# Rescheduling the routing steps on the Vector engine, with query stacking, casting and the expert-row matmul moved to match

A Trainium2 kernel in raw Bass, reviewed for correctness before it was run.

## The reference

~~~python
import numpy as np
import jax
import jax.numpy as jnp
def _softmax(x, axis=-1):
    return jax.nn.softmax(x, axis=axis)
def _gelu(x):
    return jax.nn.gelu(x, approximate=True)
def _silu(x):
    return jax.nn.silu(x)
def _sigmoid(x):
    return jax.nn.sigmoid(x)
def _layernorm(x, axis=-1, eps=1e-05):
    m = jnp.mean(x, axis=axis, keepdims=True)
    v = jnp.var(x, axis=axis, keepdims=True)
    return (x - m) / jnp.sqrt(v + eps)
def _scatter_add(tgt, idx, src, axis=0):
    return tgt.at[idx].add(src)
def _segment_sum(src, seg, n):
    return jax.ops.segment_sum(src, seg, n)
kernel_name = 'mk_prb_d1_jaxref_r8_b8db9f'
def setup_inputs(seed: int=0):
    np.random.seed(seed)
    _w = jnp.asarray
    def _L0_attn_setup():
        import jax, jax.numpy as jnp
        import numpy as np
        WIDTH = 256
        NUM_HEADS = 16
        HEAD_DIM = WIDTH // NUM_HEADS
        ROPE_DIMS = HEAD_DIM // 2
        WINDOW = 64
        ROPE_BASE = 10000.0
        NEG_INF = -1000000000.0
        def apply_rope(x, dims, offset=0, base=ROPE_BASE):
            L = x.shape[2]
            half = dims // 2
            pos = (offset + jnp.arange(L)).astype(x.dtype)
            inv_freq = jnp.exp(-jnp.log(jnp.asarray(base, x.dtype)) * (jnp.arange(0, dims, 2).astype(x.dtype) / dims))
            theta = pos[:, None] * inv_freq[None, :]
            cos = jnp.cos(theta)[None, None]
            sin = jnp.sin(theta)[None, None]
            x1 = x[..., :half]
            x2 = x[..., half:dims]
            rest = x[..., dims:]
            rx1 = x1 * cos - x2 * sin
            rx2 = x1 * sin + x2 * cos
            return jnp.concatenate([rx1, rx2, rest], axis=-1)
        key = jax.random.key(seed)
        ks = jax.random.split(key, 6)
        B, L, D, hd = (2, 256, WIDTH, HEAD_DIM)
        x = jax.random.normal(ks[0], (B, L, D), dtype=jnp.float32)
        Wq = jax.random.normal(ks[1], (D, D), dtype=jnp.float32) * 0.02
        Wk = jax.random.normal(ks[2], (D, hd), dtype=jnp.float32) * 0.02
        Wv = jax.random.normal(ks[3], (D, hd), dtype=jnp.float32) * 0.02
        Wo = jax.random.normal(ks[4], (D, D), dtype=jnp.float32) * 0.02
        bo = jax.random.normal(ks[5], (D,), dtype=jnp.float32) * 0.02
        return {'x': x, 'Wq': Wq, 'Wk': Wk, 'Wv': Wv, 'Wo': Wo, 'bo': bo}
    _L0_attn_in = _L0_attn_setup()
    def _L0_ffn_setup():
        import jax, jax.numpy as jnp
        import numpy as np
        B, T, D = (2, 128, 256)
        E, F, K = (64, 64, 4)
        S, HS = (2, 64 * 4)
        key = jax.random.key(seed)
        ks = jax.random.split(key, 9)
        s = 0.02
        f32 = jnp.float32
        return {'x': jax.random.normal(ks[0], (B, T, D), f32), 'router_w': jax.random.normal(ks[1], (D, E), f32) * s, 'router_bias': jnp.zeros((E,), f32), 'wg': jax.random.normal(ks[2], (E, D, F), f32) * s, 'wu': jax.random.normal(ks[3], (E, D, F), f32) * s, 'wd': jax.random.normal(ks[4], (E, F, D), f32) * s, 'swg': jax.random.normal(ks[5], (S, D, HS), f32) * s, 'swu': jax.random.normal(ks[6], (S, D, HS), f32) * s, 'swd': jax.random.normal(ks[7], (S, HS, D), f32) * s}
    _L0_ffn_in = _L0_ffn_setup()
    _d = {'L0_attn_x': _L0_attn_in['x'], 'L0_attn_Wq': _L0_attn_in['Wq'], 'L0_attn_Wk': _L0_attn_in['Wk'], 'L0_attn_Wv': _L0_attn_in['Wv'], 'L0_attn_Wo': _L0_attn_in['Wo'], 'L0_attn_bo': _L0_attn_in['bo'], 'L0_ffn_router_w': _L0_ffn_in['router_w'], 'L0_ffn_router_bias': _L0_ffn_in['router_bias'], 'L0_ffn_wg': _L0_ffn_in['wg'], 'L0_ffn_wu': _L0_ffn_in['wu'], 'L0_ffn_wd': _L0_ffn_in['wd'], 'L0_ffn_swg': _L0_ffn_in['swg'], 'L0_ffn_swu': _L0_ffn_in['swu'], 'L0_ffn_swd': _L0_ffn_in['swd']}
    _x0 = _d['L0_attn_x']
    _d['L0_attn_x'] = jax.random.normal(jax.random.fold_in(jax.random.key(seed), 1), (4, 512, 256), dtype=_x0.dtype)
    del _x0
    return _d
def reference(L0_attn_x, L0_attn_Wq, L0_attn_Wk, L0_attn_Wv, L0_attn_Wo, L0_attn_bo, L0_ffn_router_w, L0_ffn_router_bias, L0_ffn_wg, L0_ffn_wu, L0_ffn_wd, L0_ffn_swg, L0_ffn_swu, L0_ffn_swd):
    def _L0_attn_ref(x, Wq, Wk, Wv, Wo, bo):
        import jax, jax.numpy as jnp
        import numpy as np
        WIDTH = 256
        NUM_HEADS = 16
        HEAD_DIM = WIDTH // NUM_HEADS
        ROPE_DIMS = HEAD_DIM // 2
        WINDOW = 64
        ROPE_BASE = 10000.0
        NEG_INF = -1000000000.0
        def apply_rope(x, dims, offset=0, base=ROPE_BASE):
            L = x.shape[2]
            half = dims // 2
            pos = (offset + jnp.arange(L)).astype(x.dtype)
            inv_freq = jnp.exp(-jnp.log(jnp.asarray(base, x.dtype)) * (jnp.arange(0, dims, 2).astype(x.dtype) / dims))
            theta = pos[:, None] * inv_freq[None, :]
            cos = jnp.cos(theta)[None, None]
            sin = jnp.sin(theta)[None, None]
            x1 = x[..., :half]
            x2 = x[..., half:dims]
            rest = x[..., dims:]
            rx1 = x1 * cos - x2 * sin
            rx2 = x1 * sin + x2 * cos
            return jnp.concatenate([rx1, rx2, rest], axis=-1)
        B, L, D = x.shape
        H, hd = (NUM_HEADS, HEAD_DIM)
        scale = hd ** (-0.5)
        q = (x @ Wq).reshape(B, L, H, hd).transpose(0, 2, 1, 3)
        k = (x @ Wk).reshape(B, L, 1, hd).transpose(0, 2, 1, 3)
        v = (x @ Wv).reshape(B, L, 1, hd).transpose(0, 2, 1, 3)
        q = apply_rope(q, ROPE_DIMS)
        k = apply_rope(k, ROPE_DIMS)
        i = jnp.arange(L)[:, None]
        j = jnp.arange(L)[None, :]
        allowed = (i - j >= 0) & (i - j < WINDOW)
        mask = jnp.where(allowed, 0.0, NEG_INF).astype(x.dtype)
        scores = jnp.einsum('bhqd,bkd->bhqk', q, k[:, 0]) * scale
        scores = scores + mask[None, None]
        attn = jax.nn.softmax(scores, axis=-1)
        out = jnp.einsum('bhqk,bkd->bhqd', attn, v[:, 0])
        out = out.transpose(0, 2, 1, 3).reshape(B, L, D)
        return out @ Wo + bo
    def _L0_ffn_ref(x, router_w, router_bias, wg, wu, wd, swg, swu, swd):
        import jax, jax.numpy as jnp
        import numpy as np
        B, T, D = (2, 128, 256)
        E, F, K = (64, 64, 4)
        S, HS = (2, 64 * 4)
        b, t, d = x.shape
        flat = x.reshape(b * t, d)
        n = flat.shape[0]
        logits = flat @ router_w
        scores = jax.nn.softmax(logits, axis=-1)
        _, topk_idx = jax.lax.top_k(logits + router_bias, K)
        topk_scores = jnp.take_along_axis(scores, topk_idx, axis=-1)
        topk_scores = topk_scores / topk_scores.sum(axis=-1, keepdims=True)
        comb = jnp.zeros((n, E), dtype=flat.dtype).at[jnp.arange(n)[:, None], topk_idx].set(topk_scores)
        g = jax.nn.silu(jnp.einsum('nd,edf->nef', flat, wg))
        u = jnp.einsum('nd,edf->nef', flat, wu)
        routed = jnp.einsum('ne,nef,efd->nd', comb, g * u, wd)
        sg = jax.nn.silu(jnp.einsum('nd,sdh->nsh', flat, swg))
        su = jnp.einsum('nd,sdh->nsh', flat, swu)
        shared = jnp.einsum('nsh,shd->nd', sg * su, swd)
        return (routed + shared).reshape(b, t, d)
    x = L0_attn_x
    xn = _layernorm(x, axis=-1)
    x = x + _L0_attn_ref(xn, L0_attn_Wq, L0_attn_Wk, L0_attn_Wv, L0_attn_Wo, L0_attn_bo) + _L0_ffn_ref(xn, L0_ffn_router_w, L0_ffn_router_bias, L0_ffn_wg, L0_ffn_wu, L0_ffn_wd, L0_ffn_swg, L0_ffn_swu, L0_ffn_swd)
    return x
_drawn_inputs = setup_inputs
def setup_inputs(seed=0):
    import zlib
    import numpy as np
    out = dict(_drawn_inputs(seed))
    spreads = {'L0_ffn_router_bias': (0.0, 0.8)}
    factors = {'L0_attn_Wq': 8.0,
     'L0_attn_Wk': 8.0,
     'L0_attn_Wv': 3.671,
     'L0_attn_Wo': 3.648,
     'L0_attn_bo': 45.002,
     'L0_ffn_router_w': 8.0,
     'L0_ffn_wg': 8.0,
     'L0_ffn_wu': 8.0,
     'L0_ffn_wd': 8.0,
     'L0_ffn_swg': 8.0,
     'L0_ffn_swu': 8.0,
     'L0_ffn_swd': 8.0}
    for name, (base, spread) in spreads.items():
        noise = np.random.default_rng([zlib.crc32(name.encode()), seed]).standard_normal(out[name].shape)
        drawn = base * np.exp(spread * noise) if base else spread * noise
        out[name] = jnp.asarray(drawn.astype(out[name].dtype))
    for name, factor in factors.items():
        out[name] = (out[name] * factor).astype(out[name].dtype)
    return out
~~~

## The kernel before

This version passed the check below.

Parts that the change does not touch are left out, as marked.

~~~python
import itertools
from contextlib import ExitStack
import numpy as np
import concourse.bass as bass
from concourse import mybir
B, L, D = 4, 512, 256
H, HD = 16, 16
ROT = HD // 4
WINDOW = 64
ROPE_BASE = 10000.0
MASKED = -1.0e9
E, F, TOPK = 64, 64, 4
S, HS = 2, 256
P = 128
NT = B * L // P
TPB = L // P
NC = D // P
QB = P // WINDOW
NBLK = NT * TOPK + E - 1
GS = 4
NGRP = -(-NBLK // GS)
NQK = (H + 1) * HD
NPROJ = NQK + HD + E
FC = S * HS // P
QPARTS = (0, 0, 0, 1, 1, 2)
KPARTS = (0, 1, 2, 0, 1, 0)
SROWS = len(QPARTS) * HD
MROWS = 2
QROWS = 16
EDGE = QROWS - 1
NQG = P // QROWS
NEAR = WINDOW + EDGE
KROWS = SROWS + MROWS + 2 * EDGE
GT = 4
WE = 2 * NC * F
EPS = 1e-5
LIFT = 2.0 ** 14
BEYOND, TAKEN = 3.0e38, -3.0e38
def layout_constants():
# ... lines 40 to 44 left out
    f32 = {
# ... lines 46 to 48 left out
        "ends": np.tile(P * np.arange(E), (P, 1)),
        "row": P * part[:, None],
    }
    b16 = {
        "identb": np.eye(P),
        "before": (part[:, None] < part[None, :]),
        "ones": np.ones((P, P)),
        "ramp": np.tile(np.arange(P), (P, 1)),
# ... lines 57 to 59 left out
    sees = np.zeros((2 * EDGE, QROWS, 1), np.float32)
    sees[:EDGE, :, 0] = np.where(q[None, :] > r[:, None], MASKED, 0.0)
    sees[EDGE:, :, 0] = np.where(q[None, :] <= r[:, None], MASKED, 0.0)
    sees = np.tile(sees.reshape(2 * EDGE, 1, QROWS), (1, NQG * H, 1)).reshape(2 * EDGE, NQG * H * QROWS)
    edges = []
    for first in (True, False):
        e = np.zeros((2 * EDGE, NQG, P), np.float32)
        for u in range(NQG):
            lo = u % (WINDOW // QROWS) * QROWS
            e[:EDGE, u] = key[None, :] == lo + 1 + r[:, None]
            e[EDGE:, u] = key[None, :] == lo + 1 + WINDOW + r[:, None]
            none = (key <= lo) | (key >= lo + WINDOW + QROWS) | (first & (u < WINDOW // QROWS) & (key < WINDOW))
            e[:, u, none] = 0.0
# ... lines 73 to 83 left out
SEMAPHORES = (
# ... lines 85 to 88 left out
    "root normed_act xT_out logit proj_q kv_out expo q_part q_out exp aT th gT_out silu y_out "
    "stats moments var scaled rs normed biased route member totals_read rank_read slots rows "
    "q_left diag wslice shifted gate k_out k_near o_out max mpart max_out rden a_tok ah hs h y_out_dve gT_dve expert_read with_x with_bo based sum "
    "v_fill fill prep roped k_split weights down_weights "
# ... lines 93 to 109 left out
def build(nc, x, Wq, Wk, Wv, Wo, bo, router_w, router_bias, wg, wu, wd, swg, swu, swd, c32, c16, edges, w32, w16, out):
    f32, bf16, f16 = mybir.dt.float32, mybir.dt.bfloat16, mybir.dt.float16
    i32, u32 = mybir.dt.int32, mybir.dt.uint32
    ALU, ACT, AX = mybir.AluOpType, mybir.ActivationFunctionType, mybir.AxisListType
    ctx = ExitStack()
    s = {n: ctx.enter_context(nc.semaphore("s_" + n)) for n in SEMAPHORES}
    def sb(name, shape, dt=f32):
        return ctx.enter_context(nc.sbuf_tensor(name, shape, dt))
    def in_steps(v, *dims):
        return bass.AP(v.tensor, v.offset, [list(v.ap[0])] + [list(d) for d in dims])
    psum = ctx.enter_context(nc.psum_tensor("bank", [P, 8 * 512], f32))
# ... lines 121 to 133 left out
    base_d = nc.dram_tensor("base_d", (NT, P, D), f32, kind="Internal").ap()
    xs_d = nc.dram_tensor("xs_d", (NT * P * TOPK, D), f32, kind="Internal").ap()
    y_d = nc.dram_tensor("y_d", (NBLK * P, D), f32, kind="Internal").ap()
# ... lines 137 to 151 left out
    EG = 8
    GW = EG * WE
# ... lines 154 to 159 left out
    VW = 2 * HD
# ... lines 161 to 171 left out
    SCORES_AT = ar.o // D
    NQ = 3
# ... lines 174 to 199 left out
    NX, NW = 8, 4
# ... lines 201 to 205 left out
    OTHER_DOWN = NT * TOPK // GS + 1
    bo_late = xrow[2]
    dcur_late = [x[:, h * P:(h + 1) * P] for x in xrow[0:2] for h in range(2)]
    down_weights_of = lambda G: dcur_late if G >= OTHER_DOWN and (G - OTHER_DOWN) % 2 == 0 else dcur
    sg = rg.take(GS * P)
    hT = [rg.take(GS * P) for _ in range(2)]
    yb = [rg.take(GS * D).rearrange("p (j d) -> p j d", d=D) for _ in range(2)]
    picks = kN[0:MROWS * NQG, near_of(NT - TPB)]
    PICKS_AT = NT - 2
    aTb = yb[1][:, 0, :].rearrange("p (c n) -> p c n", c=NC)
    ob = [yb[1][:, 1 + i, :] for i in range(2)]
    XB = NT * TOPK
    x_half = [xall[:, c * P:] for c in range(NC)]
    wall_v = wall[:, :].rearrange("p (e n) -> p e n", n=WE)
    wdn_v = wdn[:, :].rearrange("p (e d) -> p e d", d=P)
    GN = GT * P
    af = Region(xall)
    wsh = af.take(NC * 2 * S * HS).rearrange("p (c g n f) -> p c g n f", c=NC, g=2, n=S)
    wshd = af.take(FC * D).rearrange("p (k d) -> p k d", k=FC)
    LATE_AT = af.o // D + E - 1
    acc = af.take(NT * D).rearrange("p (t d) -> p t d", t=NT)
    ACC_AT = af.o // D + E - 1
    hs = [af.take(FC * GN).rearrange("p (k n) -> p k n", k=FC) for _ in range(2)]
    th, ah = [af.take(GN) for _ in range(2)], [af.take(GN) for _ in range(2)]
    yk = wall[:, 0:NT * TOPK * D].rearrange("p (t k d) -> p t k d", t=NT, k=TOPK)
    out_t = out.rearrange("b (t p) d -> (b t) p d", p=P)
    small_bank = bank[6]
    small16 = small_bank[:, :].bitcast(bf16)
    rows = lambda w: w.rearrange("(p c) n -> p c n", c=NC)
    PER_T = QB * 2
    LOADS = {"wproj": 3 * 16, "wsh": 2 * S * 16, "wo": 4 * 16, "w": 2 * NC * 16, "wdn": 2 * 16}
    XT = lambda T: (T + 1) * PER_T
    last_fill = 1 + 2 + 2
    NHID = NT // GT * FC
    def shared_units():
        for i in range(NHID):
            yield "hidden", i
            if FC <= i < NHID - 2:
                yield "project", i - FC
        for T in range(NHID - 2 - FC, NT):
            yield "project", T
    gate_bank = lambda i: bank[(0, 1, 3)[i % 3]]
    up_bank = lambda i: bank[(4, 2, 7)[i % 3]]
    shared_bank = lambda T: bank[5 + T % 2][:, 0:D]
    FETCH_FIRST = 4
    SUM_FIRST = (10, 11, 12)
    FIRST = 10
    ROUTE = ((1, 1, 1), (1, 0, 1))
    route_at = lambda T: ROUTE[T] if T < len(ROUTE) else (0, 0, 2 - T % 2 if T < 12 else 1)
    EXPERT_ROW, EXPONENTS, BIAS_AT = 13, 4, 18
    SCATTERED_AT = lambda T: 6 if T in (NT - 4, NT - 3) else 4
    NORM = ((0,), (1,), (2, 3))
    on_act = lambda T: T % TPB >= TPB // 2
    ready = lambda T: (s["normed_act" if on_act(T) else "normed"], T // TPB * (TPB // 2) + T % (TPB // 2) + 1)
    AHEAD = (2,)
    LATE_TILES = (((3,), (), (4, 5), (6,)), ((7,), (), (), (8,))) + tuple(((), (), (), (t,)) for t in range(9, NT))
    late_tile = lambda T, i: LATE_TILES[T][i] if T < len(LATE_TILES) else ()
    proj_bank = lambda T: bank[5 if T in (4, 6) else 7]
    KVR = P
    KV_AT = 2
    kvr_of = lambda T: psum[:, KV_AT * 512 + T * KVR:KV_AT * 512 + (T + 1) * KVR]
    kvr_of_tiles = lambda lo, hi: psum[:, KV_AT * 512 + lo * KVR:KV_AT * 512 + hi * KVR].rearrange("p (t n) -> p t n", n=KVR)
    BUSY = 18
    in_group = lambda G: range(G * GS, min((G + 1) * GS, NBLK))
    up_bank_of = lambda G: bank[1 + G % 2]
    y_banks = lambda G: ((bank[3], bank[5]), (bank[6], bank[7]))[G % 2]
    turn_bank = lambda b: bank[4 * (b % 2)]
    turned = lambda b: (s["gT_dve"] if b % 2 == 0 else s["gT_out"], b // 2 + 1)
    turns_of = lambda G: [[b for b in range(4 * G + 6 + 2 * k, 4 * G + 8 + 2 * k) if b < XB] for k in range(2)]
    stack_bank = lambda T: bank[4 if T else 7]
    def tensor(pe):
        small_reader = []
        wide_reader = []
        def wide_free():
            if wide_reader:
                sem, n = wide_reader[-1]
                pe.wait_ge(sem, n)
        def small_free():
            if small_reader:
                sem, n = small_reader[-1]
                pe.wait_ge(sem, n)
        def transpose_x(T):
            b, t = divmod(T, TPB)
# ... lines 289 to 314 left out
        def project(T):
# ... lines 316 to 325 left out
            ins.then_inc(s["proj"], 1)
        def stack(T, i):
            if T == 0 and i == 0:
                pe.wait_ge(s["c16"], 16)
                pe.wait_ge(s["fill"], 1 + 2)
            if i == 0:
                pe.wait_ge(s["q_left"], 2 * T + 2)
            if T == 0 and i == 0:
                wide_free()
                wide_reader.append((s["q_out"], 2))
            if T == 1 and i == 0:
                kvr_read()
            if T or i:
# ... lines 339 to 348 left out
        def maxima(T, w):
            if w == 0:
                pe.wait_ge(s["k_near"], T + 1)
                pe.wait_ge(s["q_out"], 2 * T + 2)
            if T == 0 and w == 0:
                pe.wait_ge(s["edges"], 3 * 16)
            for e in range(2):
# ... lines 356 to 364 left out
                ins.then_inc(s["by_query"], 1)
        def place(T):
            pe.wait_ge(s["mpart"], 2 * T + 2)
            small_free()
# ... lines 369 to 376 left out
        def scores(T, w, e):
            n = PER_T * T + 2 * w + e
            if w == 0 and e == 0:
                pe.wait_ge(s[f"placed{T % 2}"], (T // 2 + 1) * MROWS * 16)
            if n == 0:
# ... lines 382 to 389 left out
        def last_scores(w):
            T = NT - 1
# ... lines 392 to 545 left out
        def down(G):
# ... lines 547 to 556 left out
            for i in in_group(G):
                j = i % GS
                for half, o in enumerate(y_banks(G)):
                    rows64 = slice(half * F, (half + 1) * F)
                    ins = pe.matmul(o[:, j * P:(j + 1) * P], hT[G % 2][rows64, j * P:(j + 1) * P],
                                    down_weights_of(G)[j][rows64, :],
                                    start=True, stop=True)
                    if i == in_group(G).stop - 1:
                        ins.then_inc(s["down"], 1)
        busy()
        for T in range(NT):
            transpose_x(T)
            if T >= 1:
                keys_and_logits(T - 1)
            if T in (2, 4):
                project(T // 2 - 1)
            if T == 12:
                stack(0, 0)
            if T == 13:
                stack_k(0)
            if T == 14:
                stack(0, 1)
        keys_and_logits(NT - 1)
        for t in AHEAD:
            project(t)
        stack_k(1)
        for T in range(NT):
            maxima(T, 0)
            for t in late_tile(T, 0):
                project(t)
            if T + 1 < NT:
                stack(T + 1, 0)
            for t in late_tile(T, 1):
                project(t)
            if T > 1:
                tokens(T - 2)
            maxima(T, 1)
            for t in late_tile(T, 2):
                project(t)
            if T == 0:
                totals()
                for i in range(2):
                    rank(i)
            if T:
                scores(T - 1, 0, 0)
                scores(T - 1, 0, 1)
            if T + 1 < NT:
                stack(T + 1, 1)
            if T > 1:
                attention(T - 2)
            if T:
                scores(T - 1, 1, 0)
                scores(T - 1, 1, 1)
            for t in late_tile(T, 3):
                project(t)
            place(T)
            if 0 < T < NT - 1:
                weigh(T - 1, 0)
            if T + 2 < NT:
                stack_k(T + 2)
            if 0 < T < NT - 1:
                weigh(T - 1, 1)
            if T == EXPERT_ROW:
                expert_row()
            if 1 < T < NT - 1:
                project_out(T - 2)
        weigh(NT - 2, 0)
        last_scores(0)
        last_maxima(0)
        weigh(NT - 2, 1)
        project_out(NT - 3)
        turns(0, 2)
        last_scores(1)
        last_maxima(1)
        tokens(NT - 2)
        weigh(NT - 1, 0)
        turns(2, 4)
        weigh(NT - 1, 1)
        attention(NT - 2)
        turns(4, 6)
# ... lines 637 to 667 left out
    def scalar(act):
        act.dma_start(cf[:, :], c32).then_inc(s["c32"], 16)
        act.dma_start(wproj[:, :, NQK + HD:], rows(router_w)).then_inc(s["router"], 16)
        def root(n):
            ts = slice(NORM[n][0] * TPB, (NORM[n][-1] + 1) * TPB)
            act.wait_ge(s["var"], n + 1)
            act.activation(newt[:, ts], var[:, ts], ACT.Sqrt).then_inc(s["root"], 1)
        def normalize(T):
            b, t = divmod(T, TPB)
# ... lines 677 to 687 left out
        def copy_kv(b):
            ts = slice(b * TPB, (b + 1) * TPB)
            act.wait_ge(s["kvr"], ts.stop)
            act.activation(qkv[:, ts, H * HD:NQK + HD], kvr_of_tiles(ts.start, ts.stop)[:, :, 0:2 * HD], ACT.Copy,
                           scale=0.5).then_inc(s["kv_out"], 1)
        def copy_logits(i):
            act.wait_ge(s["biased"], i + 1)
            act.activation(logit[:, 8 * i:8 * i + 8, :], kvr_of_tiles(8 * i, 8 * i + 8)[:, :, 2 * HD:2 * HD + E],
                           ACT.Copy).then_inc(s["logit"], 1)
        def cast(T, part):
            q, qt = qk[:, T, 0:H, :], qtok[T % 2]
            n, first = QPARTS.count(part), QPARTS.index(part)
# ... lines 700 to 706 left out
            act.activation(qt[:, :, first:first + n, :], source.unsqueeze(2).to_broadcast([P, H, n, HD]),
                           ACT.Copy).then_inc(s["q_part"], 1)
        def stack(T, i):
            act.wait_ge(s["q_T"], 2 * T + i + 1)
            if T >= NQ and i == 0:
                act.wait_ge(s["by_key"], XT(T - NQ))
            o = stack_bank(T)[:, :].bitcast(bf16).rearrange("p (h n) -> p h n", n=P)
            act.activation(qS[0:SROWS + MROWS, T % NQ, :, 8 * i:8 * i + 8, :].rearrange("p u h q -> p h u q"),
                           o[0:SROWS + MROWS].rearrange("p h (u q) -> p h u q", u=NQG), ACT.Copy).then_inc(s["q_out"], 1)
        def scores(T, w, e):
            n = QB * T + w
            if n >= 2 and e == 0:
                act.wait_ge(s["weighted"], n - 1)
            act.wait_ge(s["by_key"], 2 * n + e + 1)
# ... lines 721 to 750 left out
        def silu(G):
            n = len(in_group(G)) * P
            act.wait_ge(s["up"], in_group(G).stop)
            if G:
                act.wait_ge(s["h"], G)
            act.activation(sg[0:F, 0:n], up_bank_of(G)[0:F, 0:n], ACT.Silu).then_inc(s["silu"], 1)
        def copy_y(G):
            n = len(in_group(G))
            act.wait_ge(s["down"], 2 * (G + 1))
            if G == 1:
# ... lines 761 to 772 left out
        for T in range(NT):
            if T in (5, 9, 13):
                copy_kv(T // TPB - 1)
            if T in (3, 5):
                copy_q(T // 2 - 1)
            copy_xT(T)
            if T == 2:
                root(1)
            if T == 3:
                normalize(6)
                normalize(7)
            if T == 7:
                root(2)
                normalize(10)
                normalize(11)
            if T in (9, 10):
                normalize(T + 5)
            if T == 5:
                cast(0, 0)
            if T == 8:
                cast(0, 1)
            if T == 12:
                cast(1, 0)
            if T == 13:
                stack(0, 0)
            if T == 14:
                cast(1, 1)
            if T == 15:
                stack(0, 1)
        copy_kv(B - 1)
        copy_logits(0)
        copy_q(AHEAD[0])
        copy_logits(1)
        for T in range(NT):
            for t in late_tile(T, 0):
                copy_q(t)
            if T + 2 < NT:
                cast(T + 2, 0)
            if T + 1 < NT:
                stack(T + 1, 0)
            for t in late_tile(T, 1):
                copy_q(t)
            if T + 2 < NT:
                cast(T + 2, 1)
            for t in late_tile(T, 2):
                copy_q(t)
            if T:
                scores(T - 1, 0, 0)
                scores(T - 1, 0, 1)
            if T > 1:
                attention(T - 2)
            if T:
                scores(T - 1, 1, 0)
                scores(T - 1, 1, 1)
            for t in late_tile(T, 3):
                copy_q(t)
            if T + 1 < NT:
                stack(T + 1, 1)
            if T == 0:
                act.wait_ge(s["c32"], 16)
                act.activation(unread[:, :], ident[:, 0:1], ACT.Exp)
            if T == EXPONENTS:
                exponents()
        scores(NT - 1, 0, 0)
        scores(NT - 1, 0, 1)
        turn(1)
        scores(NT - 1, 1, 0)
        scores(NT - 1, 1, 1)
        turn(3)
        attention(NT - 2)
        turn(5)
        act.activation(unread[:, :], ident[:, 0:1], ACT.Silu)
        turn(7)
        silu(0)
        attention(NT - 1)
        turn(9)
        for G in range(1, NGRP + 1):
            if G == NGRP - 1:
                copy_y(G - 1)
            if G < NGRP:
                silu(G)
            for b in turns_of(G)[0][1:]:
                turn(b)
            if G != NGRP - 1:
                copy_y(G - 1)
            for b in turns_of(G)[1][1:]:
                turn(b)
            if G == NGRP - 1:
                act.activation(unread[:, :], ident[:, 0:1], ACT.Tanh)
        shared()
    def vector(dve):
        rs_n = [0]
        def rs(ins):
# ... lines 866 to 876 left out
        def variance(n):
            ts = slice(NORM[n][0] * TPB, (NORM[n][-1] + 1) * TPB)
            dve.wait_ge(s["moments"], ts.stop)
            dve.tensor_scalar(var[:, ts], mv[:, ts, 1], EPS, None, ALU.add).then_inc(s["var"], 1)
        def scale(n):
            ts = slice(NORM[n][0] * TPB, (NORM[n][-1] + 1) * TPB)
            dve.wait_ge(s["root"], n + 1)
            rs(dve.reciprocal(rstd[:, ts], newt[:, ts]))
            rs(dve.tensor_tensor(newt[:, ts], rstd[:, ts], rstd[:, ts], ALU.mult))
            rs(dve.tensor_tensor(newt[:, ts], newt[:, ts], var[:, ts], ALU.mult))
            rs(dve.tensor_scalar(newt[:, ts], newt[:, ts], -0.5, 1.5, ALU.mult, ALU.add))
            dve.tensor_tensor(rstd[:, ts], rstd[:, ts], newt[:, ts], ALU.mult).then_inc(s["scaled"], 1)
            dve.wait_ge(s["scaled"], 2 * n + 1)
            dve.scalar_tensor_tensor(newt[:, ts], mv[:, ts, 0], -1.0, rstd[:, ts], ALU.mult, ALU.mult).then_inc(s["scaled"], 1)
        def normalize(b, n):
            dve.wait_ge(s["scaled"], 2 * n + 1)
            for t in range(TPB // 2):
                T = b * TPB + t
                dve.tensor_scalar(x_n[b][:, t, :], x_in[b][:, t, :], mv[:, T, 0:1], rstd[:, T:T + 1],
                                  ALU.subtract, ALU.mult).then_inc(s["normed"], 1)
        def stack(T):
            dve.wait_ge(s["k_T"], T + 1)
            if T == 0:
# ... lines 900 to 903 left out
            dve.tensor_copy(kS[0:SROWS + MROWS, (T + 1) % 2, 0:WINDOW],
                            small16[0:SROWS + MROWS, P - WINDOW:P]).then_inc(s["k_out"], 1)
        def near(T):
            there = [t for t in range(T) if near_of(t) == near_of(T)]
            if there:
# ... lines 909 to 927 left out
        def split(T):
# ... lines 929 to 934 left out
            dve.tensor_tensor(m[:, 1, :], f, m[:, 0, :], ALU.subtract).then_inc(s["mpart"], 1)
        def place(T):
            dve.wait_ge(s["max_T"], T + 1)
            if T >= 2:
# ... lines 939 to 980 left out
        def chain(ins):
            route_n[0] += 1
            ins.then_inc(s["route"], 1)
            dve.wait_ge(s["route"], route_n[0])
        over_k = lambda v: v.unsqueeze(2).to_broadcast([P, NT, TOPK])
        def routing():
# ... lines 987 to 990 left out
            for i in range(2):
                ts = slice(8 * i, 8 * i + 8)
                dve.wait_ge(s["kvr"], ts.stop)
                dve.wait_ge(s["kv_out"], 2 * (i + 1))
                dve.tensor_tensor(biased[:, ts, 0:E], kvr_of_tiles(ts.start, ts.stop)[:, :, 2 * HD:2 * HD + E],
                                  bias_sb[:, :].unsqueeze(1).to_broadcast([P, 8, E]), ALU.add).then_inc(s["biased"], 1)
                dve.wait_ge(s["biased"], i + 1)
                for t in range(8 * i, 8 * i + 8):
                    ins = dve.max(top8[:, t, :], biased[:, t, 0:E])
                chain(ins)
                chain(dve.memset(top8[:, ts, TOPK:], BEYOND))
                yield
                for t in range(8 * i, 8 * i + 8):
                    ins = dve.match_replace(left_over[:, t, :], top8[:, t, :], biased[:, t, :], TAKEN)
                chain(ins)
                dve.tensor_tensor(member[:, ts, :], left_over[:, ts, 0:E], biased[:, ts, 0:E],
                                  ALU.not_equal).then_inc(s["member"], 1)
                yield
            dve.wait_ge(s["totals"], 1)
            dve.tensor_copy(starts, small_bank[:, 0:2 * E].rearrange("p (i e) -> p i e", i=2)).then_inc(s["totals_read"], 1)
            dve.wait_ge(s["totals_read"], 1)
            dve.memset(cmp, 1.0)
            chain(dve.tensor_tensor(total, starts[:, 0, :], starts[:, 1, :], ALU.add))
            chain(dve.tensor_tensor_scan(ends, cmp, total, 0.0, ALU.mult, ALU.add))
            chain(dve.tensor_tensor(total, ends, total, ALU.subtract))
            chain(dve.tensor_tensor(starts[:, 1, :], starts[:, 0, :], total, ALU.add))
            chain(dve.tensor_copy(starts[:, 0, :], total))
            yield
            for i in range(2):
                ts = slice(8 * i, 8 * i + 8)
                dve.wait_ge(s["ranked"], i + 1)
                dve.tensor_tensor(lifted[:, ts, :], bank[2 + i][:, :].rearrange("p (t e) -> p t e", e=E),
                                  starts[:, i, :].unsqueeze(1).to_broadcast([P, 8, E]), ALU.add).then_inc(s["rank_read"], 1)
                dve.wait_ge(s["rank_read"], i + 1)
                for t in range(8 * i, 8 * i + 8):
                    ins = dve.max(pos8[:, t, :], lifted[:, t, :])
                chain(ins)
                dve.tensor_scalar(slot_i[:, ts, :], pos8[:, ts, 0:TOPK], -LIFT, None, ALU.add).then_inc(s["slots"], 1)
                yield
            chain(dve.scalar_tensor_tensor(ends, ends, 1.0, k32["ends"], ALU.max, ALU.add))
            chain(dve.tensor_scalar(cmp, ends, k32["row"], None, ALU.is_le))
            chain(dve.tensor_reduce(blk_expert, cmp, AX.X, ALU.add))
            chain(dve.tensor_scalar(blk_expert, blk_expert, float(E - 1), None, ALU.min))
            chain(dve.tensor_scalar(diag, ident, blk_expert, None, ALU.mult))
            dve.memset(onesf, 1.0).then_inc(s["diag"], 1)
            yield
            for i in range(4):
                for t in range(4 * i, 4 * i + 4):
                    ins = dve.max_index(arg8[:, t, :], pos8[:, t, :], lifted[:, t, :])
                chain(ins)
                yield
                if i == 1:
                    dve.wait_ge(s["logit"], 2)
                    chain(dve.tensor_reduce(emax, logit, AX.X, ALU.max))
                    dve.tensor_tensor(expo, logit, emax.unsqueeze(2).to_broadcast([P, NT, E]),
                                      ALU.subtract).then_inc(s["shifted"], 1)
                    yield
            chain(dve.tensor_copy(expert, arg8[:, :, 0:TOPK]))
            chain(dve.tensor_scalar(pos8[:, :, 0:TOPK], pos8[:, :, 0:TOPK], -LIFT, None, ALU.add))
            dve.scalar_tensor_tensor(y_row[:, :, :], expert, float(P), pos8[:, :, 0:TOPK], ALU.mult,
                                     ALU.add).then_inc(s["rows"], 1)
            yield
            dve.wait_ge(s["expo"], 1)
            chain(dve.tensor_reduce(esum, expo, AX.X, ALU.add))
            chain(dve.reciprocal(esum, esum))
            yield
            chain(dve.tensor_tensor(lifted, expo, member, ALU.mult))
            yield
            for i in range(2):
                for t in range(8 * i, 8 * i + 8):
                    ins = dve.max(gate8[:, t, :], lifted[:, t, :])
                chain(ins)
                yield
            for i in range(4):
                for t in range(4 * i, 4 * i + 4):
                    ins = dve.max_index(arg8[:, t, :], gate8[:, t, :], lifted[:, t, :])
                chain(ins)
                yield
            chain(dve.tensor_copy(gate_of, arg8[:, :, 0:TOPK]))
            by_slot = lambda v: v.unsqueeze(3).to_broadcast([P, NT, TOPK, TOPK])
# ... lines 1071 to 1073 left out
            chain(dve.tensor_reduce(gate[:, :, :], same, AX.X, ALU.add))
            yield
            chain(dve.tensor_tensor(gate[:, :, :], gate[:, :, :], over_k(esum), ALU.mult))
            chain(dve.tensor_reduce(emax, gate[:, :, :], AX.X, ALU.add))
            chain(dve.reciprocal(emax, emax))
            dve.tensor_tensor(gate[:, :, :], gate[:, :, :], over_k(emax), ALU.mult).then_inc(s["gate"], 1)
            yield
            dve.wait_ge(s["expert_row"], 1)
            dve.wait_ge(s["diag"], 1)
            dve.tensor_copy(erow, bank[7][:, 0:P]).then_inc(s["expert_read"], 1)
            dve.wait_ge(s["expert_read"], 1)
            chain(dve.tensor_scalar(wslice[0:1, 0, :], erow[0:1, :], float(WE), None, ALU.mult))
            yield
            chain(dve.tensor_scalar(wslice[0:1, 1, :], erow[0:1, :], float(P), None, ALU.mult))
            chain(dve.scalar_tensor_tensor(diag[0:1, :], erow[0:1, :], -1.0, k16["ramp"][0:1, :], ALU.mult, ALU.add))
            chain(dve.tensor_scalar(diag[0:1, :], diag[0:1, :], float(NT * TOPK - 1), None, ALU.min))
            dve.tensor_scalar(wslice[0:1, 2, :], diag[0:1, :], float(D), None, ALU.mult).then_inc(s["wslice"], 1)
        def hidden(G):
            n = len(in_group(G)) * P
            dve.wait_ge(s["silu"], G + 1)
            if G >= 2:
                dve.wait_ge(s["down"], 2 * (G - 1))
            for half in (slice(0, F), slice(F, P)):
                ins = dve.tensor_tensor(hT[G % 2][half, 0:n], up_bank_of(G)[F:P, 0:n], sg[0:F, 0:n], ALU.mult)
            ins.then_inc(s["h"], 1)
        def copy_last_y(G):
            n = len(in_group(G))
            dve.wait_ge(s["down"], 2 * (G + 1))
            dve.wait_ge(s[f"y{G % 2}"], G // 2 * 16)
            dve.tensor_copy(yb[G % 2][:, 0:n, P:2 * P], y_banks(G)[1][:, 0:n * P].rearrange("p (j d) -> p j d", d=P)).then_inc(s["y_out_dve"], 1)
        def shared_hidden(i):
# ... lines 1105 to 1109 left out
            dve.wait_ge(s["ah"], i + 1)
            if k == 0 and g >= 2:
                dve.wait_ge(s["projected"], (g - 1) * GT)
            dve.scalar_tensor_tensor(hs[g % 2][:, k, :], ah[i % 2], 0.5, up_bank(i), ALU.mult, ALU.mult).then_inc(s["hs"], 1)
# ... lines 1114 to 1156 left out
        variance(2)
        scale(2)
        normalize(2, 2)
        normalize(3, 2)
        leave(0, 0)
        leave(0, 1)
        route = routing()
        next(route)
        leave(1, 0)
        next(route)
        stack(0)
        near(0)
        leave(1, 1)
        next(route)
        for T in range(NT):
            steps = route_at(T)
            if T + 1 < NT:
                stack(T + 1)
            maxima(T, 0)
            if T + 2 < NT:
                leave(T + 2, 0)
            if T > 2:
                add_x(T - 3)
            if T > 1:
                tokens(T - 2)
            for _ in range(steps[0]):
                next(route, None)
            maxima(T, 1)
            split(T)
            for _ in range(steps[1]):
                next(route, None)
            if T + 2 < NT:
                leave(T + 2, 1)
            place(T)
            for _ in range(steps[2]):
                next(route, None)
            if T + 1 < NT:
                near(T + 1)
            if T:
                output(T - 1)
        turn(0)
        add_x(NT - 3)
        tokens(NT - 2)
        turn(2)
        output(NT - 1)
        turn(4)
        add_x(NT - 2)
        tokens(NT - 1)
        turn(6)
        hidden(0)
        turn(8)
        for G in range(1, NGRP + 1):
            if G == 1:
                add_x(NT - 1)
            for b in turns_of(G)[0][:1]:
                turn(b)
            if G == NGRP - 1:
                copy_last_y(G - 1)
            if G < NGRP:
                hidden(G)
            for b in turns_of(G)[1][:1]:
                turn(b)
            if NGRP - B <= G < NGRP:
                add_bias(G - (NGRP - B))
        copy_last_y(NGRP - 1)
        for i in range(NHID - 2):
            shared_hidden(i)
            if i >= FC:
                add_shared(i - FC)
                sum_up(i - FC)
# ... lines 1227 to 1240 left out
    def gpsimd(pool):
# ... lines 1242 to 1256 left out
        def prepare_k(b):
            ts = slice(b * TPB, (b + 1) * TPB)
            pool.wait_ge(s["kv_out"], b + 1)
            k = qk[:, ts, H, :]
            x1, x2 = k[:, :, 0:ROT], k[:, :, ROT:2 * ROT]
            cs = k32["cos"].rearrange("p (t d) -> p t d", d=ROT)
# ... lines 1263 to 1268 left out
            prep(pool.tensor_tensor(x2, krope[2], krope[3], ALU.add))
            parts = ktok[:, ts, 0:SROWS].rearrange("p t (i d) -> p t i d", d=HD)
            twice = lambda v: v.unsqueeze(2).to_broadcast([P, TPB, 2, HD])
            pool.tensor_copy(parts[:, :, 0:4:3, :], twice(k))
# ... lines 1273 to 1277 left out
        def rotate(T):
# ... lines 1279 to 1285 left out
            pool.tensor_tensor(rope[0], x12, over(k32["cos"]), ALU.mult)
            yield
            prep(pool.tensor_tensor(rope[1], x12, over(k32["sin"]), ALU.mult))
            yield
            pool.tensor_tensor(x12[:, :, 0], rope[0][:, :, 0], rope[1][:, :, 1], ALU.subtract)
            yield
            pool.tensor_tensor(x12[:, :, 1], rope[0][:, :, 1], rope[1][:, :, 0], ALU.add).then_inc(s["roped"], 1)
            yield
        def scatter():
            pool.wait_ge(s["normed"], NT // 2)
            pool.wait_ge(s["normed_act"], NT // 2)
            for T in range(NT):
                b, t = divmod(T, TPB)
                pool.wait_ge(s["slots"], T // (NT // 2) + 1)
                for k in range(TOPK):
                    pool.indirect_dma_start(out=xs_d, out_offset=bass.IndirectOffsetOnAxis(ap=slot_i[:, T, k:k + 1], axis=0),
                                            in_=x_n[b][:, t, :], in_offset=None).then_inc(s["scattered"], 16)
                    yield
        expert_reg, down_reg = [[[ctx.enter_context(pool.register(f"{what}{n}_{i}")) for i in range(GS)] for n in range(2)]
                                for what in ("expert", "down")]
# ... lines 1306 to 1309 left out
        def pick_weights(G):
# ... lines 1311 to 1315 left out
            for i in in_group(G):
                if i < E and i % EG == 0:
                    pool.wait_ge(s[f"w{i // EG}"], LOADS["w"])
                if i >= NW:
# ... lines 1320 to 1325 left out
        def pick_down(G):
# ... lines 1327 to 1334 left out
            for i in in_group(G):
                if i < E and i % EG == 0:
                    pool.wait_ge(s[f"wdn{i // EG}"], LOADS["wdn"])
                o = pool.snap(down_reg[G % 2][i % GS], min_val=0, max_val=(E - 1) * P)
# ... lines 1339 to 1354 left out
        for T in range(NT):
            pieces = rotate(T + TPB) if T < NT - TPB else iter(())
            for i in range(SCATTERED_AT(T)):
                if T > 0:
# ... lines 1359 to 1362 left out
                    else:
                        pool.wait_ge(s["weighted"], QB * (T - 1) + min(i, 4) - 2)
                next(slots, None)
                next(pieces, None)
        for _ in slots:
            pass
# ... lines 1369 to 1378 left out
        def fetch(T, k, of):
            pool.indirect_dma_start(out=yk[:, T, k, :], out_offset=None, in_=of,
                                    in_offset=bass.IndirectOffsetOnAxis(ap=y_row[:, T, k:k + 1], axis=0)
                                    ).then_inc(s[f"fetched{T}" if T < NT - 1 else f"last_fetched{k}"], 16)
# ... lines 1383 to 1391 left out
    def sync(sp):
        def load_x(b):
            sp.dma_start(x_in[b], x_b[b]).then_inc(s[f"x{b}"], 16)
        def load_experts(groups):
            for i in groups:
                for half in range(2):
                    es = slice(i * EG + half * EG // 2, i * EG + (half + 1) * EG // 2)
                    for g, w in enumerate((wg, wu)):
                        sp.dma_start(wall_v[:, es, g * NC * F:(g + 1) * NC * F],
                                     w[es].rearrange("e (p c) f -> p e (c f)", c=NC)).then_inc(s[f"w{i}"], 16)
                        yield
        load_x(0)
        load_x(1)
# ... lines 1405 to 1427 left out
        def load_v1(b):
            ts = slice(b * TPB, (b + 1) * TPB)
            sp.wait_ge(s["kv_out"], b + 1)
            sp.dma_start(v1[WINDOW:P, ts, 0:HD], v0[0:WINDOW, ts, 0:HD]).then_inc(s[f"v1_{b}"], 16)
            sp.dma_start(v1[0:WINDOW, b * TPB + 1:(b + 1) * TPB, 0:HD],
                         v0[WINDOW:P, b * TPB:(b + 1) * TPB - 1, 0:HD]).then_inc(s[f"v1_{b}"], 16)
        def load_down(groups):
            for j in groups:
# ... lines 1436 to 1438 left out
                for h in range(2):
                    sp.dma_start(wdn_v[h * F:(h + 1) * F, es],
                                 wd[es, :, h * P:(h + 1) * P].rearrange("e f d -> f e d")).then_inc(s[f"wdn{j}"], 16)
                    yield
        def place(T):
            sp.wait_ge(s["max_out"], T + 1)
            if T >= NQ:
# ... lines 1446 to 1469 left out
        DOWN_AT, NEXT_DOWN_AT = 7, 12
# ... lines 1471 to 1527 left out
        def load_base():
            sp.wait_ge(s["up"], ACC_AT)
            for b in range(B):
                ts = slice(b * TPB, (b + 1) * TPB)
                sp.dma_start(acc[:, ts, :], base_d[ts].rearrange("t p d -> p t d")).then_inc(s[f"acc{b}"], 16)
                yield
        late, base = load_late(), load_base()
# ... lines 1535 to 1565 left out
_INS = ["x", "Wq", "Wk", "Wv", "Wo", "bo", "router_w", "router_bias", "wg", "wu", "wd", "swg", "swu", "swd"]
def kernel(**inputs):
# ... lines 1568 to 1574 left out
    args = [nc.dram_tensor(n, a.shape, mybir.dt.from_np(a.dtype), kind="ExternalInput").ap() for n, a in arrays.items()]
    out = nc.dram_tensor("out_0", (B, L, D), mybir.dt.float32, kind="ExternalOutput").ap()
# ... lines 1577 to 1580 left out
~~~

## The change

The change spreads the routing work more evenly over the attention loop. Both rank banks are read in one early step, so the Tensor engine gets banks 2 and 3 back sooner, and a fourth step position lets some routing run before `place(T)`. The second half of `stack(1, 1)` moves ahead of the totals and ranks, and `cast(3, 0)` moves to the end of the first trip, so later queries are ready earlier. `EXPERT_ROW` moves from trip 13 to trip 12 so the expert row is computed sooner.

~~~diff
--- before.py
+++ after.py
@@ -249,11 +249,12 @@
     shared_bank = lambda T: bank[5 + T % 2][:, 0:D]
     FETCH_FIRST = 4
     SUM_FIRST = (10, 11, 12)
     FIRST = 10
-    ROUTE = ((1, 1, 1), (1, 0, 1))
-    route_at = lambda T: ROUTE[T] if T < len(ROUTE) else (0, 0, 2 - T % 2 if T < 12 else 1)
-    EXPERT_ROW, EXPONENTS, BIAS_AT = 13, 4, 18
+    ROUTE = ((1, 1, 0, 1), (1, 1, 0, 0), (0, 0, 1, 1), (0, 0, 1, 0), (0, 0, 1, 1), (0, 0, 1, 0), (0, 0, 1, 1), (0, 0, 1, 0),
+             (0, 0, 1, 1), (0, 0, 0, 1), (0, 0, 1, 1), (0, 0, 1, 1))
+    route_at = lambda T: ROUTE[T] if T < len(ROUTE) else (0, 0, 0, 1)
+    EXPERT_ROW, EXPONENTS, BIAS_AT = 12, 4, 18
     SCATTERED_AT = lambda T: 6 if T in (NT - 4, NT - 3) else 4
     NORM = ((0,), (1,), (2, 3))
     on_act = lambda T: T % TPB >= TPB // 2
     ready = lambda T: (s["normed_act" if on_act(T) else "normed"], T // TPB * (TPB // 2) + T % (TPB // 2) + 1)
@@ -593,15 +594,16 @@
             maxima(T, 1)
             for t in late_tile(T, 2):
                 project(t)
             if T == 0:
+                stack(1, 1)
                 totals()
                 for i in range(2):
                     rank(i)
             if T:
                 scores(T - 1, 0, 0)
                 scores(T - 1, 0, 1)
-            if T + 1 < NT:
+            if 0 < T < NT - 1:
                 stack(T + 1, 1)
             if T > 1:
                 attention(T - 2)
             if T:
@@ -805,9 +807,9 @@
         copy_logits(1)
         for T in range(NT):
             for t in late_tile(T, 0):
                 copy_q(t)
-            if T + 2 < NT:
+            if T + 2 < NT and T != 1:
                 cast(T + 2, 0)
             if T + 1 < NT:
                 stack(T + 1, 0)
             for t in late_tile(T, 1):
@@ -815,8 +817,10 @@
             if T + 2 < NT:
                 cast(T + 2, 1)
             for t in late_tile(T, 2):
                 copy_q(t)
+            if T == 0:
+                stack(1, 1)
             if T:
                 scores(T - 1, 0, 0)
                 scores(T - 1, 0, 1)
             if T > 1:
@@ -825,11 +829,12 @@
                 scores(T - 1, 1, 0)
                 scores(T - 1, 1, 1)
             for t in late_tile(T, 3):
                 copy_q(t)
-            if T + 1 < NT:
+            if 0 < T < NT - 1:
                 stack(T + 1, 1)
             if T == 0:
+                cast(3, 0)
                 act.wait_ge(s["c32"], 16)
                 act.activation(unread[:, :], ident[:, 0:1], ACT.Exp)
             if T == EXPONENTS:
                 exponents()
@@ -1020,8 +1025,11 @@
                 ts = slice(8 * i, 8 * i + 8)
                 dve.wait_ge(s["ranked"], i + 1)
                 dve.tensor_tensor(lifted[:, ts, :], bank[2 + i][:, :].rearrange("p (t e) -> p t e", e=E),
                                   starts[:, i, :].unsqueeze(1).to_broadcast([P, 8, E]), ALU.add).then_inc(s["rank_read"], 1)
+            yield
+            for i in range(2):
+                ts = slice(8 * i, 8 * i + 8)
                 dve.wait_ge(s["rank_read"], i + 1)
                 for t in range(8 * i, 8 * i + 8):
                     ins = dve.max(pos8[:, t, :], lifted[:, t, :])
                 chain(ins)
@@ -1186,12 +1194,16 @@
             for _ in range(steps[1]):
                 next(route, None)
             if T + 2 < NT:
                 leave(T + 2, 1)
-            place(T)
             for _ in range(steps[2]):
                 next(route, None)
-            if T + 1 < NT:
+            place(T)
+            if T == 0:
+                near(1)
+            for _ in range(steps[3]):
+                next(route, None)
+            if 0 < T < NT - 1:
                 near(T + 1)
             if T:
                 output(T - 1)
         turn(0)
~~~

## The check

The check is the build for the chip, then a run in the instruction-level simulator with its race detector on. The run must end, and the outputs must be finite and agree with the reference within bounds. The ways it can end:

A. it passes
B. a data race: two accesses to the same memory (SBUF, PSUM or DRAM) that nothing orders, a PSUM bank conflict among them
C. a semaphore race: a wait that different increments can meet, or an increment or clear that is not ordered with a wait and can change what the wait sees
D. deadlock or hang: instructions wait on each other for ever, whether the build finds the cycle, the simulator stops, or the run times out
E. NaN or inf turns up in an output or on the way
F. wrong values: finite, but they differ from the reference by more than the check allows
G. a read of memory that was never written or still holds another tile's data, or an access out of bounds
H. the build refuses the kernel: no space, an operand or instruction that the hardware rules do not allow, or a check of the builder such as low-precision accumulation
I. the chip stops the program with an error

## The review, before the run

**Query path (safe).**
- The Tensor engine still issues stacks in the order (1,0), (1,1), (2,0), so the `q_T` and `q_out` counts keep their meaning.
- The Scalar engine's `stack(1, 1)` now follows `copy_q(4)` and `copy_q(5)`. That matches the Tensor engine, where `stack(1, 1)` follows `project(5)` and precedes `project(6)`.
- `cast(3, 0)` rewrites `qtok[1]`. It sits after the Scalar engine's `stack(1, 1)`, which waits for `q_T >= 4`, so the transposes that read that buffer are finished.
- Cast order is still (2,0), (2,1), (3,0), (3,1), because `T != 1` drops the old call.
- `cast(3, 0)` presumably needs `rotate(3)`. The GpSimd loop starts at `rotate(T + TPB)`, so `rotate(3)` comes before the first `slots` wait.

**Rank banks and slots (safe).**
- Both `lifted` adds now run at trip 0 and bring `rank_read` to 2, earlier than before. A wait on it before banks 2 and 3 are reused is met sooner.
- The second loop recomputes `ts` and waits for `rank_read` at `i + 1`. Both increments come from one in-order engine.
- `slots` reaches 1 and 2 in trip 1 instead of trips 0 and 1. GpSimd blocks at its first scatter until then, which delays `rotate(4)` and `cast(4, 0)`. The Scalar engine needs that cast only in its trip 2, so there is no cycle.

**`near` and `place` (safe).** `near(1)` still follows `place(0)`. For later trips the order is still place, steps, near.

**Exponents (safe).** `shifted` now comes in trip 4, before `place(4)`. `exponents()` ends the Scalar engine's trip 4, after the casts the Vector engine needs to get there. `expo` is read in trip 6.

**Expert row (least trust).** The generator gained one `yield`. Counting segments in the new code:
- four for the two selection halves, then totals as 5, `lifted` as 6, slots as 7 and 8, and `diag` as 9;
- index search and `shifted` as 10 to 14, rows as 15, `esum` as 16, the product as 17;
- `gate8` as 18 and 19, `arg8` as 20 to 23, the gate reduction as 24, normalisation as 25, and the `expert_row` read as 26.

Three segments run before the loop. The new ROUTE entries add 3+2+2+1+2+1+2+1+2+1+2+2 = 21, giving 24 after trip 11, 25 after trip 12 and 26 in trip 13. The old count was 23 after trip 11, with the read as segment 25, also in trip 13. The extra step at trip 11 only pays for the extra `yield`. The read stays in trip 13, in the step after `place(13)`, while the Tensor engine's `expert_row()` moved to trip 12.

This matters if bank 7 is shared, and the code points that way:
- `stack(0, 0)` uses bank 7 with `wide_free()` and `wide_reader.append`, and `proj_bank` is bank 7 except for tiles 4 and 6.
- The Vector engine runs `add_x(T - 3)` immediately before `tokens(T - 2)`, as a shared output bank would need.
- `expert_read` has the same form as `totals_read` and `rank_read`, semaphores that release a bank to the Tensor engine.
- `diag` was ready in trip 1, yet the old `EXPERT_ROW` was exactly the trip in which the row is read.

With that sharing, `project_out(10)` follows `expert_row()` in trip 12 and waits for `expert_read >= 1`. Only segment 26 raises it, behind `maxima(13, 0)` and `place(13)` on the Vector engine. Those wait for Tensor engine matmuls of trip 13, which are queued behind `project_out(10)`. The two engines wait on each other for ever.

The old order closed because `place(13)` was issued before `expert_row()` in the same trip.

The body of `expert_row()` is not shown. If the bank is shared without that wait, the fault would be a race on bank 7. If nothing else uses the bank until the tail, the version passes.

**Numerics and shapes.** The arithmetic is unchanged, and no new operand shapes appear.

Chances: A 0.17, B 0.06, C 0.02, D 0.70, E 0.01, F 0.02, G 0.01, H 0.01, I 0.00

Forecast: D

## The result

The version deadlocked.

~~~text
DeadlockException: Deadlock detected!
simulate(): machine quiescent with 16 timeline(s) still parked — deadlock:
  core 0 I-1777: parked on DeviceAcquire { device: Engine { engine: PE, component: WAIT_STAGE }, role: OTHER, parts: DeviceParts { mask: 65535, mode: 0 } }
  core 0 I-1777: parked on SemWait { wait: SyncWait { sync_type: semaphore, id: 221, ant_name: Some("s_expert_read"), wait_mode: sem_ge_imm, wait_value: Some(1), wait_reg: None }, receive_overhead_ns: 29 }
  core 0 I-1778: parked on DeviceAcquire { device: Engine { engine: PE, component: WAIT_STAGE }, role: OTHER, parts: DeviceParts { mask: 65535, mode: 0 } }
  core 0 I-1781: parked on DeviceAcquire { device: Engine { engine: PE, component: WAIT_STAGE }, role: OTHER, parts: DeviceParts { mask: 65535, mode: 0 } }
  core 0 I-190: parked on SemWait { wait: SyncWait { sync_type: semaphore, id: 222, ant_name: Some("s_with_x"), wait_mode: sem_ge_imm, wait_value: Some(11), wait_reg: None }, receive_overhead_ns: 0 }
  core 0 I-5254: parked on SemWait { wait: SyncWait { sync_type: semaphore, id: 158, ant_name: Some("s_q_T"), wait_mode: sem_ge_imm, wait_value: Some(29), wait_reg: None }, receive_overhead_ns: 4 }
  core 0 I-6461: parked on SemWait { wait: SyncWait { sync_type: semaphore, id: 160, ant_name: Some("s_by_query"), wait_mode: sem_ge_imm, wait_value: Some(53), wait_reg: None }, receive_overhead_ns: 7 }
  core 0 I-6463: parked on DeviceAcquire { device: Engine { engine: DVE, component: WAIT_STAGE }, role: OTHER, parts: DeviceParts { mask: 65535, mode: 0 } }
  core 0 I-6465: parked on DeviceAcquire { device: Engine { engine: DVE, component: WAIT_STAGE }, role: OTHER, parts: DeviceParts { mask: 65535, mode: 0 } }
  core 0 I-6467: parked on DeviceAcquire { device: Engine { engine: DVE, component: WAIT_STAGE }, role: OTHER, parts: DeviceParts { mask: 65535, mode: 0 } }
  core 0 I-7514: parked on SemWait { wait: SyncWait { sync_type: semaphore, id: 160, ant_name: Some("s_by_query"), wait_mode: sem_ge_imm, wait_value: Some(54), wait_reg: None }, receive_overhead_ns: 8 }
  Core 0: PE waits for DVE, DVE waits for PE.
  Core 0: PE is stuck at I-1777 (Matmult, kernel.py:448): s_expert_read (Sem221) is 0 and must be >= 1. DVE I-6491 (TensorCopy, kernel.py:1091) would add 1, but comes 18 instructions after I-6461, where DVE is stuck.
  Core 0: DVE is stuck at I-6461 (TensorReduce, kernel.py:930): s_by_query (Sem160) is 52 and must be >= 53. PE I-1785 (Matmult, kernel.py:363) would add 1, but comes 6 instructions after I-1777, where PE is stuck; 11 more instructions would add to it.
[cut]
~~~

## The repair

A later version passed the same check. Against the failing version:

~~~diff
--- before.py
+++ after.py
@@ -247,19 +247,19 @@
     gate_bank = lambda i: bank[(0, 1, 3)[i % 3]]
     up_bank = lambda i: bank[(4, 2, 7)[i % 3]]
     shared_bank = lambda T: bank[5 + T % 2][:, 0:D]
     FETCH_FIRST = 4
     SUM_FIRST = (10, 11, 12)
     FIRST = 10
     ROUTE = ((1, 1, 0, 1), (1, 1, 0, 0), (0, 0, 1, 1), (0, 0, 1, 0), (0, 0, 1, 1), (0, 0, 1, 0), (0, 0, 1, 1), (0, 0, 1, 0),
              (0, 0, 1, 1), (0, 0, 0, 1), (0, 0, 1, 1), (0, 0, 1, 1))
     route_at = lambda T: ROUTE[T] if T < len(ROUTE) else (0, 0, 0, 1)
-    EXPERT_ROW, EXPONENTS, BIAS_AT = 12, 4, 18
+    EXPERT_ROW, EXPONENTS, BIAS_AT = 13, 4, 18
     SCATTERED_AT = lambda T: 6 if T in (NT - 4, NT - 3) else 4
     NORM = ((0,), (1,), (2, 3))
     on_act = lambda T: T % TPB >= TPB // 2
     ready = lambda T: (s["normed_act" if on_act(T) else "normed"], T // TPB * (TPB // 2) + T % (TPB // 2) + 1)
     AHEAD = (2,)
     LATE_TILES = (((3,), (), (4, 5), (6,)), ((7,), (), (), (8,))) + tuple(((), (), (), (t,)) for t in range(9, NT))
     late_tile = lambda T, i: LATE_TILES[T][i] if T < len(LATE_TILES) else ()
     proj_bank = lambda T: bank[5 if T in (4, 6) else 7]
     KVR = P
@@ -605,27 +605,27 @@
             if 0 < T < NT - 1:
                 stack(T + 1, 1)
             if T > 1:
                 attention(T - 2)
             if T:
                 scores(T - 1, 1, 0)
                 scores(T - 1, 1, 1)
             for t in late_tile(T, 3):
                 project(t)
+            if T == EXPERT_ROW:
+                expert_row()
             place(T)
             if 0 < T < NT - 1:
                 weigh(T - 1, 0)
             if T + 2 < NT:
                 stack_k(T + 2)
             if 0 < T < NT - 1:
                 weigh(T - 1, 1)
-            if T == EXPERT_ROW:
-                expert_row()
             if 1 < T < NT - 1:
                 project_out(T - 2)
         weigh(NT - 2, 0)
         last_scores(0)
         last_maxima(0)
         weigh(NT - 2, 1)
         project_out(NT - 3)
         turns(0, 2)
         last_scores(1)
~~~

## Which parts matter

Each of these was run through the same check:

- only the part of the repair at lines 256 to 256 (from `EXPERT_ROW, EXPONENTS, BIAS_AT = 12, 4, 18`) of the failing version: passed the check
- only the part of the repair at lines 614 to 614 (from `place(T)`) of the failing version: deadlocked, as before
- only the part of the repair at lines 621 to 622 (from `if T == EXPERT_ROW:`) of the failing version: deadlocked, as before

## Why

**The fault.** The change moves the Tensor engine's `expert_row()` one trip earlier (`EXPERT_ROW, EXPONENTS, BIAS_AT = 12, 4, 18`). The Vector engine's read of that row, `dve.tensor_copy(erow, bank[7][:, 0:P]).then_inc(s["expert_read"], 1)`, stays in trip 13.

**Where the read falls.** It opens the 26th segment of `routing()`. Three `next(route)` calls come before the loop. The twelve `ROUTE` entries add 21, so 24 segments are done after trip 11, 25 after trip 12 and the 26th in trip 13. That trip's tuple is `(0, 0, 0, 1)`, so the step follows `place(13)`. In the old code the read was segment 25, with 23 done after trip 11, so it was in trip 13 as well. The extra trip-11 step only pays for the new `yield`.

**Code order, Tensor engine.** Trip 12 ends with `place(12)`, the `weigh` and `stack_k` calls, `expert_row()` and `project_out(10)`. Trip 13 then opens with `maxima(13, 0)`.

**Code order, Vector engine.** Trip 13 runs `stack(14)`, `maxima(13, 0)`, ..., `place(13)` and then the read.

**Who waits for whom.** The Tensor engine stands at I-1777, which needs `s_expert_read` at 1. The only thing that raises it, I-6491, is 18 instructions past the Vector engine's stop. The Vector engine stands at I-6461, which needs `s_by_query` at 53.

Each `maxima` call adds 2, so a trip adds 4, and 52 is exactly trips 0 to 12. The tool's I-1785 plus 11 more makes 12, which is trips 13 to 15. The 53rd increment is therefore the first of `maxima(13, 0)`, 6 instructions behind the Tensor engine's stop. The cycle is closed.

The wait on `s_q_T` for 29 matches the Scalar engine's `stack(14, 0)`, whose transposes also lie behind the stopped matmul. It follows from the cycle and does not cause it.

**The repair.** Setting `EXPERT_ROW` to 13 passed on its own, so that line removes the fault. `project_out(11)` is now the first `project_out` after the row. By then the Tensor engine has issued both halves of `maxima(13, ...)`, `tokens(11)` and `place(13)`, so the Vector engine can reach its read. This cures the order and does not merely quiet the check.

The other two parts move `expert_row()` in front of `place(T)`, and they are not needed:
- The insertion alone issues the row twice in trip 12, with `project_out(10)` still ahead of `maxima(13, 0)`. It deadlocked.
- The deletion alone issues no row at all. The read's own `dve.wait_ge(s["expert_row"], 1)` could then hardly be met, so that deadlock says little about the order.

Moving the read into trip 12, with two steps after `place(12)`, should also break the cycle (not run).

**Not settled.** The bodies of `expert_row()` and `project_out()` are left out. That kernel.py:448 lies in `project_out` rests on order: it is the only call between `expert_row()` and `maxima(13, 0)`. A wait on `s_expert_read` ahead of `expert_row()` could never be met. Why the matmul waits, presumably because it writes bank 7, is inferred.

## On a chip

Yes, by reasoning; no chip run is shown. The Trainium skill's pages on the tensor engine and on debugging hangs say that matmuls run in program order and that an unsatisfiable set of semaphore waits hangs a kernel, so the two engines would stand still until the execution timeout.

## The review in hindsight

The forecast was right, and so was the mechanism. The step that decided it was counting both sides. The generator gained a `yield` and `ROUTE` gained a step to pay for it, so the read stayed in trip 13 while `EXPERT_ROW` went to 12. The review then put the waiting `project_out(10)` ahead of `maxima(13, 0)` on the Tensor engine, and the read behind it on the Vector engine. The tool's two waits, on `s_expert_read` and `s_by_query`, bear that order out.

The wait itself was inferred from shared use of bank 7 and marked as such, which was fair because the bodies are left out.

One sentence gives a condition that held in the old code but is stronger than needed: "The old order closed because `place(13)` was issued before `expert_row()` in the same trip." What counts is that `maxima(13, ...)` and `place(13)` come before the matmul that waits for `expert_read`. The repaired version issues `expert_row()` before `place(13)` and passes, because `project_out(11)` still follows `place(13)`. The printed loop already put `project_out(T - 2)` last in the trip, so the weaker condition could have been read from it.

## What to carry to other kernels

When a producer moves to an earlier trip, count again in which trip its consumer runs, and check what the producer's engine issues between the two. If an instruction there waits for the consumer's release, everything the consumer's engine needs beforehand from the producer's engine, directly or through other engines, must come ahead of that instruction. Where a consumer is a step of a generator, an added `yield` can use up an added step, so count segments against `next` calls to the end. The instruction that must come late is the one that waits for the release, not the producer itself.
